# A change to a kernel

A Trainium2 kernel in raw Bass. Each change is traced through the code before it is run; then its result is given, and at the end why.

## The inputs

The reference program's inputs, by name, type and shape:

~~~text
x: float32 [16, 512, 256]
adj: int32 [16, 512, 512]
L0_gnn_Wq: float32 [256, 256]
L0_gnn_Wk: float32 [256, 256]
L0_gnn_Wv: float32 [256, 256]
L0_gnn_Wg: float32 [256, 512]
L0_gnn_bg: float32 [256]
L0_ffn_router_w: float32 [256, 8]
L0_ffn_Wg: float32 [8, 256, 512]
L0_ffn_Wu: float32 [8, 256, 512]
L0_ffn_Wd: float32 [8, 512, 256]
L0_ffn_Sg: float32 [256, 512]
L0_ffn_Su: float32 [256, 512]
L0_ffn_Sd: float32 [512, 256]
~~~

## The kernel

This version passes the check below. Parts that the changes do not touch are left out, as marked.

~~~python
from collections import namedtuple
from contextlib import ExitStack
import concourse.bass as bass
from concourse import mybir
P = 128
F32 = mybir.dt.float32
F32R = mybir.dt.float32r
BF16 = mybir.dt.bfloat16
I32 = mybir.dt.int32
U32 = mybir.dt.uint32
U16 = mybir.dt.uint16
ALU = mybir.AluOpType
ACT = mybir.ActivationFunctionType
AX_X = mybir.AxisListType.X
LN_EPS = 1e-5
MASKED = -1e30
BLOCK = 512
XW = 256 + 4
UNIT_AT = {"L0": 0, "M0": 1, "Q1": 2, "K1": 4, "V0": 6, "V1": 8, "C0": 10, "C1": 11, "R0": 12, "Z0": 14, "Z1": 15, "Z2": 16,
           "Z3": 17, "P0": 18, "P1": 19, "Q0": 22, "K0": 24, "X0": 29, "X1": 30}
HALVES = "QKV"
ACT_AT = {"exp": 5}
DVE_AT = {"choose": 3, "mark": 4, "weigh": 6, "place": 14, "stat": 12, "var": 12, "bias0": 4, "bias1": 16, "gate": (17, 19),
          "x1": (18, 20), "stat2": (19, 21), "var2": 23}
POOL_AT = {"diff": 8, "x1": 10, "rstd": 12, "xn": 13, "rstd2": 24, "xn2": 25}
SCATTER_AT = {16 + j: j for j in range(8)}
SEAM_BANKS = {"L0": 5, "M0": 5, "C0": 4, "C1": 5, "R0": 4, "Z0": 5, "Z1": 4, "Z2": 5, "Z3": 4, "X0": 5, "X1": 4}
LAST_BANKS = {"L0": 5, "M0": 4, "R0": 5}
SEAM_HEAD = 4
SEAM_BEHIND = {"M0": "L0", "C1": "M0", "R0": "C0", "Z0": "C1", "Z1": "R0", "Z2": "Z0", "Z3": "Z1", "X0": "Z2", "X1": "Z3"}
LAST_BEHIND = {"L0": "X0", "M0": "X1", "R0": "L0"}
SEAM_RANKS = 14
SHARED_AT = {21: 0, 24: 1, 27: 2}
FIRST_HIGH, FIRST_LOW = 24, 26
COUNT, SPLIT, TABLES, HALF_TABLES = 7, 8, 9, 10
# ... lines 36 to 54 left out
def attention_phase(nc, sems, held, banks, x, adj, wqkv, wgate, bg, router_w, xn_dram, x1_dram, xt2_dram, xg_dram,
                    ident, msum, xn2, xs, idx, s_scat, region):
    NB, N, D = x.shape
    NT = N // P
    NH = 8
    DK = D // NH
    KF = D // P
    HPT = P // DK
    SCALE = float(DK) ** -0.5
    E = router_w.shape[1]
    TURN = 3
    EXP = 1
    EVAC = 4
    PV = 12
    BACK = 21
    RING = 8
    GRP = 4
    TB_ = 2 * GRP
    HALF = 2 * P
    POS = NH * NT
    if True:
        def sb(name, shape, dt=F32):
            return held.enter_context(nc.sbuf_tensor(name, shape, dt))
        def sem(name):
            return sems.enter_context(nc.semaphore(name))
        S = banks[0:2]
        T = banks[2:4]
        C = banks[4]
        G = banks[5:8]
        QH, QL, KH, KL = range(4)
        SR = 3 * DK
# ... lines 86 to 105 left out
        c_tok = sb("c_tok", [P, NT, D])
        ct_h = sb("ct_h", [P, KF, N], F32R)
        ct_l = sb("ct_l", [P, KF, N], F32R)
        z = sb("z", [P, NT, D])
        diff = sb("diff", [P, NT, D])
        x1 = sb("x1", [P, NT, D])
        xs_meta = f32(xs[:, :, D:XW])
        wg_h = sb("wg_h", [P, 2 * KF, D], F32R)
        wg_l = sb("wg_l", [P, 2 * KF, D], F32R)
        bgt = sb("bgt", [P, D])
        bgh = sb("bgh", [P, D], F32R)
        bg2 = sb("bg2", [P, D], F32R)
        pick2 = sb("pick2", [P, P], F32R)
# ... lines 119 to 182 left out
        s_el = sem("s_el")
        s_rt0 = sem("s_rt0")
        s_lo = sem("s_lo")
        s_half = sem("s_half")
        s_pick = sem("s_pick")
        s_halves = sem("s_halves")
        s_held_pe, s_held_dve, s_held_pool, s_held_sp = (sem(f"s_held_{e}") for e in ("pe", "dve", "pool", "sp"))
        RT_MAX = NT
        RT_IX = RT_MAX + NT
        RT_EF = RT_IX + 1
        RT_OH = RT_EF + 1
        RT_MB = RT_OH + 1
        RT_DL = RT_MB + 1
        RT_MSD = RT_DL + 1
        RT_EA = RT_MSD + 1
        RT_W0 = RT_EA + 1
        RT_W1 = RT_W0 + 3
        RT_MS = RT_W1 + 1
        RT_PICK = RT_MS + 1
        RT_SLOT = RT_PICK + 1
        RT_IDX = RT_SLOT + 1
        RT = RT_IDX
# ... lines 205 to 208 left out
        UNITS = {p: name for name, p in sorted(UNIT_AT.items(), key=lambda x: x[1])}
        ORDER = list(UNITS.values())
        NU = len(ORDER)
        HI = [u for u in ORDER if u[0] in "PQKC"]
        PIECES = {p: [] for p in range(POS)}
        END_AT = {}
# ... lines 215 to 219 left out
        DONE = {p: [u for u in ORDER if END_AT[u] == p] for p in range(POS)}
        def has(b, name, att, pre, post):
            kind = name[0]
            return (late(b) if kind in "RLM" else att if kind == "V" or name in ("Q1", "K1") else
                    post if kind in "CZX" else pre)
        def late(b):
            return b >= 2 if isinstance(b, int) else True
        def unit(b, name):
            return (b + 1) * NU + ORDER.index(name)
        def bank(b, name):
            if b >= NB:
                return banks[(SEAM_BANKS if b == NB else LAST_BANKS)[name]]
            return G[unit(b, name) % 3]
        def hi_index(b, name):
            return (b + 1) * len(HI) + HI.index(name)
        def flags(b):
            return (b + 1) % 2, 0 <= b < NB, b < NB - 1, 1 <= b <= NB
        def behind(b, p, lag, att):
            if p >= lag:
                return b, p - lag, att
            before = att if not isinstance(b, int) else 0 < b <= NB
            return b - 1, p - lag + POS, before
        def tile_of(p):
            return p // 16, p // 8 % 2, p % GRP, 2 * (p // 8 % 2) + p % 8 // GRP
        def pieces(b, p):
            if b == NB and p == UNIT_AT["R0"]:
                return [u for u in PIECES[p] if u[0] != "R0"]
            if b == NB and p == SEAM_RANKS:
                return [("R0", 0, True)] + PIECES[p]
            return PIECES[p]
        def first(b):
            return isinstance(b, int) and b == -1
        def send_head(eng, r, part=range(3)):
            m, j = r // HPT, r % HPT
            for rows in part:
                a, c = [(QH, KH), (QL, KH), (QH, KL)][rows]
                eng.dma_start(f32(stack[DK * rows:DK * rows + DK, r, :, :]),
                              f32(qk[DK * j:DK * j + DK, m, a:c + 1:c - a, :])).then_inc(s_ref[r], 16)
        def sync(sp):
# ... lines 259 to 266 left out
            def refs(batch, unit_done, heads):
                for r in heads:
                    sp.wait_ge(g_free, unit_done)
                    send_head(sp, r)
            def begin(b):
                par, att, pre, post = flags(b)
                B = b + 1
                A = b - 1
# ... lines 275 to 301 left out
            def end(b):
                par, att, pre, post = flags(b)
                B = b + 1
                A = b - 1
# ... lines 306 to 340 left out
        def tensor(pe):
            pe.wait_ge(s_const, 9)
            def split(out, lh, ll, rh, rl, first, last):
                pe.matmul(out, lh, rh, start=first, stop=False)
                pe.matmul(out, lh, rl, start=False, stop=False)
                return pe.matmul(out, ll, rh, start=False, stop=last)
            def turn(out, src, kf):
                for i in range(NT):
                    last = pe.transpose(out[:, P * i:P * i + P], src[:, i, P * kf:P * kf + P], ident[:, :])
                return last
            def do_unit(b, par, name, piece, end):
                B, A = b + 1, b - 1
# ... lines 353 to 423 left out
            def at(b, p):
                par, att, pre, post = flags(b)
                if att:
# ... lines 427 to 433 left out
                    pe.matmul(S[p % 2][:, :], stack[0:SR, hd, 0, P * tq:P * tq + P], stack[0:SR, hd, 1, :],
                              start=True, stop=True).then_inc(s_full, 1)
                eb, ep, was = behind(b, p, TURN, att)
                if was:
# ... lines 438 to 473 left out
        def scalar(act):
            zf = z[:, :, :].rearrange("p i d -> p (i d)")
            df = diff[:, :, :].rearrange("p i d -> p (i d)")
            def evacuate(b, par, name):
                B, A = b + 1, b - 1
# ... lines 479 to 483 left out
                if name[0] == "P":
                    act.activation(xt_h[par][:, k, :], o[:, :], ACT.Copy).then_inc(g_hi, 1)
                elif name[0] in "QK":
                    if name[0] == "Q":
# ... lines 488 to 502 left out
            def second_choice(A):
                act.wait_ge(s_rt, A * RT + RT_DL)
                act.activation(el[:, :], dl[:, :], ACT.Exp).then_inc(s_el, 1)
            def at(b, p):
                par, att, pre, post = flags(b)
                A = b - 1
                if first(b) and p == UNIT_AT["P0"] + 1:
                    act.wait_ge(s_w, 80)
                    act.activation(wqkv_h[:, 0, :], zf[:, 0:3 * D], ACT.Copy).then_inc(s_set, 1)
                    act.activation(wqkv_h[:, 1, :], df[:, 0:3 * D], ACT.Copy).then_inc(s_set, 1)
                if first(b) and p == UNIT_AT["P1"] + 2:
                    act.activation(wg_h[:, :, :], x1[:, :, :], ACT.Copy).then_inc(s_set, 1)
                for name in ["L0"] if b > NB and p == 0 else [] if b > NB and p == 1 else DONE.get(p - 1, []):
                    if name[0] in "RVX":
# ... lines 517 to 527 left out
                if was:
# ... lines 529 to 533 left out
                    act.activation(pt[r][:, j, :, P * (tq % 2):P * (tq % 2) + P],
                                   T[ep % 2][:, :].rearrange("p (k q) -> p k q", q=P),
                                   ACT.Copy).then_inc(t_free, 1)
                eb, ep, was = behind(b, p, EXP, att)
                if was:
# ... lines 539 to 547 left out
                if was and ep % 16 == 0:
                    g = ep // 16
                    act.wait_ge(pv, eb * 4 + 2 * g + 2)
                    if not (isinstance(eb, int) and eb == 0):
                        act.wait_ge(b_full, eb * 2 + g - 1)
                    act.activation(ct[g][:, :], C[:, :], ACT.Copy).then_inc(s_ct, 1)
                if p == ACT_AT["exp"] and late(b):
                    second_choice(b - 2)
# ... lines 556 to 560 left out
        def vector(dve):
# ... lines 562 to 567 left out
            def split_qkv():
                dve.wait_ge(s_set, 3)
                dve.tensor_tensor(wqkv_l[:, 0, :], zf[:, 0:3 * D], f32(wqkv_h[:, 0, :]), ALU.subtract).then_inc(s_lo, 1)
                dve.tensor_tensor(wqkv_l[:, 1, :], df[:, 0:3 * D], f32(wqkv_h[:, 1, :]), ALU.subtract).then_inc(s_lo, 1)
            def prepare():
                dve.memset(msum[:, :], 0.0).then_inc(s_rt0, 1)
                dve.wait_ge(s_const, 9)
                dve.tensor_scalar(xs_meta[:, :, 3], tok_i[:, :], -float(N), None, ALU.add).then_inc(s_rt0, 1)
                dve.tensor_copy(iota_e[:, :], iota_i[:, :]).then_inc(s_rt0, 1)
                dve.wait_ge(s_rt0, 3)
                dve.tensor_scalar(start_e[:, :], iota_e[:, :], float(region), None, ALU.mult).then_inc(s_rt0, 1)
                dve.tensor_copy(bgh[:, :], bgt[:, :]).then_inc(s_set, 1)
                dve.wait_ge(s_pick, 2)
                dve.tensor_copy(rw_wide[:, :, 0:E], rw[:, :, :]).then_inc(s_pick, 1)
                dve.wait_ge(s_set, 5)
                dve.tensor_tensor(wg_l[:, :, :], x1[:, :, :], f32(wg_h[:, :, :]), ALU.subtract).then_inc(s_lo, 1)
                dve.tensor_tensor(bg2[:, :], bgt[:, :], f32(bgh[:, :]), ALU.subtract).then_inc(s_lo, 1)
                dve.wait_ge(s_lo, 4)
                dve.tensor_copy(bg2[0:1, :], bgh[0:1, :]).then_inc(s_lo, 1)
                dve.wait_ge(s_lo, 5)
                dve.wait_ge(s_rt0, 4)
                dve.wait_ge(s_pick, 3)
                dve.nop().then_inc(s_set, 2)
            def scores_mask(b, par, k):
                B = b + 1
                dve.wait_ge(s_adj, B * 32 + 16 * k + 16)
                if not isinstance(b, int) or b >= 1:
                    dve.wait_ge(s_done, b * POS)
                dve.tensor_scalar(bias_q[par][:, 2 * k:2 * k + 2, :], adj_i[:, :, :], 0.0, MASKED,
                                  ALU.is_equal, ALU.mult).then_inc(s_bias, 1)
            def first_batch():
                dve.wait_ge(s_x, 16)
                statistics(xn, stats, s_stat, 0, range(NT))
                variance(stats, mv, vr, s_stat, 0)
                dve.wait_ge(s_rstd, 1)
                for i in range(NT):
                    dve.tensor_scalar(xn[:, i, :], xn[:, i, :], mv[:, i, 0:1], rstd[:, i:i + 1],
                                      ALU.subtract, ALU.mult).then_inc(s_xn, 1)
                scores_mask(-1, 0, 0)
            def low(b, par, name):
                B, A = b + 1, b - 1
# ... lines 609 to 636 left out
            def skip(b, name):
                if name in HI:
                    dve.wait_ge(g_hi, hi_index(b, name) + 1)
                else:
                    dve.wait_ge(g_full, unit(b, name) + 1)
                dve.wait_ge(g_free, unit(b, name))
                dve.nop().then_inc(g_free, 1)
            def statistics(src, st, s, base, tiles):
                if 0 in tiles:
                    dve.wait_ge(s, base)
                for i in tiles:
                    dve.bn_stats(st[:, i, :], src[:, i, :]).then_inc(s, 1)
            def variance(st, m, va, s, base):
                dve.wait_ge(s, base + NT)
                dve.nop().then_inc(s_held_dve, 1)
                for i in range(NT):
                    dve.bn_aggr(m[:, i, :], st[:, i, :]).then_inc(s, 1)
                dve.wait_ge(s, base + 2 * NT)
                dve.tensor_scalar(va[:, :], m[:, :, 1], LN_EPS, None, ALU.add).then_inc(s, 1)
# ... lines 656 to 697 left out
            def weigh(A):
                rt = A * RT
                wv = xs_meta[:, :, 0:2]
                dve.wait_ge(s_el, A + 1)
                dve.wait_ge(s_scat, A * 16 * 2 * NT)
                dve.tensor_scalar(ea[:, :], el[:, :], 1.0, None, ALU.add).then_inc(s_rt, 1)
                dve.wait_ge(s_rt, rt + RT_EA)
                dve.reciprocal(wv[:, :, 0], ea[:, :]).then_inc(s_rt, 1)
                dve.wait_ge(s_rt, rt + RT_W0)
                dve.tensor_copy(xs_meta[:, :, 2], ef[:, :, 0]).then_inc(s_rt, 1)
                dve.tensor_scalar(xs_meta[:, :, 3], xs_meta[:, :, 3], float(N), None, ALU.add).then_inc(s_rt, 1)
                dve.tensor_tensor(wv[:, :, 1], el[:, :], wv[:, :, 0], ALU.mult).then_inc(s_rt, 1)
            def place(b, par):
# ... lines 711 to 724 left out
            def at(b, p):
                par, att, pre, post = flags(b)
                B, A = b + 1, b - 1
# ... lines 728 to 798 left out
        def pool(pool):
            for m in (ident, ident_b):
                pool.memset(m[:, :], 0.0).then_inc(s_const, 1)
            pool.memset(below[:, :], 1.0).then_inc(s_const, 1)
            pool.memset(ones_b[:, :], 1.0).then_inc(s_const, 1)
            pool.memset(mhalf[:, :], -0.5).then_inc(s_half, 1)
            pool.wait_ge(s_const, 4)
            for m in (ident, ident_b):
                pool.affine_select(out=m[:, :], in_=m[:, :], compare_op=ALU.not_equal, fill=1.0, base=0,
                                   pattern=[[-1, P]], channel_multiplier=1).then_inc(s_const, 1)
            pool.affine_select(out=below[:, :], in_=below[:, :], compare_op=ALU.is_gt, fill=0.0, base=0,
                               pattern=[[1, P]], channel_multiplier=-1).then_inc(s_const, 1)
            pool.iota(iota_i[:, :], [[1, E]], base=0, channel_multiplier=0).then_inc(s_const, 1)
# ... lines 812 to 814 left out
            xn2_half = xn2[:, :, :].bitcast(U16).rearrange("p i (d h) -> p i d h", h=2)
            def scatter(A, j):
                if j == 0:
                    pool.wait_ge(s_rt, A * RT + RT_IDX)
                    pool.nop().then_inc(s_held_pool, 1)
                    pool.wait_ge(s_halves, A * 2 + 2)
                i, k = j // 2, j % 2
                pool.indirect_dma_start(
                    out=xg_dram, out_offset=bass.IndirectOffsetOnAxis(ap=idx[:, i, k:k + 1], axis=0),
                    in_=xs[:, i, :], in_offset=None).then_inc(s_scat, 16)
            def at(b, p):
                par, att, pre, post = flags(b)
                B, A = b + 1, b - 1
# ... lines 828 to 857 left out
                if post and p == POOL_AT["xn2"]:
                    pool.wait_ge(s_rstd2, A + 1)
                    if A > 0:
                        pool.wait_ge(g_full, unit(b - 1, "X1") + 1)
                        pool.nop().then_inc(s_held_pool, 1)
                        pool.wait_ge(s_halves, A * 2)
                    for i in range(NT):
                        pool.tensor_scalar(xn2[:, i, :], x1[:, i, :], mv2[:, i, 0:1], rstd2[:, i:i + 1],
                                           ALU.subtract, ALU.mult).then_inc(s_xn2, 1)
                    pool.wait_ge(s_scat, A * 16 * 2 * NT)
                    pool.nop().then_inc(s_held_pool, 1)
                    pool.wait_ge(s_xn2, A * NT + NT)
                    for h in range(2):
                        pool.tensor_copy(xs_half[:, :, D * h:D * h + D], xn2_half[:, :, :, 1 - h]).then_inc(s_halves, 1)
            return at, scatter
        return Attention(sync, tensor, scalar, vector, pool, unit, RT, s_done, t_free, t_full, pv, s_rt, g_full, g_free,
                         s_st, s_ref, s_xnst)
def ffn_phase(nc, sems, held, banks, att, w_dram, xt2_dram, x1_dram, xg_dram, out, ident, msum, s_scat, nb, slots,
              region, experts, inter):
    D = out.shape[1]
    TOKENS = nb * BLOCK
    KF = D // P
    MT = inter // P
    NT = BLOCK // P
    SH = nb
    HB = BLOCK // 2
    NHALF = experts - 1
    NF = ((2 * TOKENS + experts * (HB - 1)) // HB - NHALF) // 2
    NPAIR = NHALF // 2
    NL = NF + NPAIR
    NR = NF + NHALF
    NBLK = SH + NR
    assert NHALF % 2 == 1 and 2 * NF + NHALF == (2 * TOKENS + experts * (HB - 1)) // HB
    GU = 2 * KF * inter
    WC = GU + MT * D
    CH = WC // 3
    assert CH == KF * inter == MT * D
    assert SH % 2 == 0 and NR % 2 == 1 and NT % 2 == 0
    MAXB = TOKENS // BLOCK
    def is_half(r):
        return r in (5, 11, 16, 22, 27, 33) or r == NR - 1
    def tiles(n):
        return NT // 2 if n >= SH and is_half(n - SH) else NT
    def place_of(r):
        halves = sum(is_half(q) for q in range(r))
        return halves if is_half(r) else r - halves
    def acc(r):
        return 16 * sum(tiles(SH + q) for q in range(r))
    assert sum(is_half(r) for r in range(NR)) == NHALF
    W0, W1, WE, WT = range(4)
    UNUSED = experts * region
    if True:
        def sb(name, shape, dt=F32):
            return held.enter_context(nc.sbuf_tensor(name, shape, dt))
        def sem(name):
            return sems.enter_context(nc.semaphore(name))
        GB, UB, TB, OB = banks[0:2], banks[2:4], banks[4:6], banks[6:8]
        raw1 = sb("raw1", [P, WC])
        wh1, wl1 = (sb(name, [P, WC], F32R) for name in ("wh1", "wl1"))
        xh0, xl0 = (sb(name, [P, KF, BLOCK], F32R) for name in ("xh0", "xl0"))
        xb0 = sb("xb0", [P, NT, XW])
        xb1 = sb("xb1", [P, NT, XW])
        xh1, xl1 = (sb(name, [P, KF, BLOCK], F32R) for name in ("xh1", "xl1"))
        ah0, al0 = (sb(name, [P, MT, BLOCK], F32R) for name in ("ah0", "al0"))
        sg = [sb(f"sg{s}", [P, BLOCK]) for s in range(2)]
        am = [sb(f"am{s}", [P, BLOCK]) for s in range(2)]
        ah1, al1 = (sb(name, [P, MT, BLOCK], F32R) for name in ("ah1", "al1"))
        x1b = [sb(f"x1b{s}", [P, NT, D]) for s in range(2)]
# ... lines 926 to 928 left out
        pad = sb("pad", [P, NT, XW])
        padi = sb("padi", [P, NT], I32)
# ... lines 931 to 975 left out
        own = sb("own", [P, 1])
        wa = sb("wa", [P, NT])
        wb = sb("wb", [P, NT])
        RING = 4
        wt = [sb(f"wt{i}", [P, NT]) for i in range(RING)]
        ix = [sb(f"ix{i}", [P, NT], U32) for i in range(RING)]
        xt16 = [sb(f"xt16_{s}", [P, 2 * KF, BLOCK], U16) for s in range(2)]
        xm = [sb(f"xm{s}", [P, NT, XW - D]) for s in range(2)]
        raw0 = sb("raw0", [P, WC])
        wh0, wl0 = (sb(name, [P, WC], F32R) for name in ("wh0", "wl0"))
        raw, wh, wl = [raw0, raw1], [wh0, wh1], [wl0, wl1]
        s_ones = sem("s_ones")
        s_k = sem("s_k")
        s_cnt = sem("s_cnt")
        s_tb = sem("s_tb")
        s_th = sem("s_th")
        s_pad = sem("s_pad")
        s_tail = sem("s_tail")
        s_raws = [sem(f"s_raws{t}") for t in range(3)]
        s_raw = [sem(f"s_raw{s}") for s in range(2)]
        s_xb = [sem(f"s_xb{s}") for s in range(2)]
        s_xt = [sem(f"s_xt{s}") for s in range(2)]
        s_xm = [sem(f"s_xm{s}") for s in range(2)]
        s_word = sem("s_word")
        s_x1b = [sem(f"s_x1b{s}") for s in range(2)]
        s_yb = [sem(f"s_yb{s}") for s in range(2)]
        s_acc = sem("s_acc")
        s_wh = sem("s_wh")
        s_wl = sem("s_wl")
        s_tk = sem("s_tk")
        x_hi = sem("x_hi")
        x_lo = sem("x_lo")
# ... lines 1008 to 1016 left out
        TB_N = 20
        TH_N = 15
        K0 = 9
        K1 = K0 + 8
        TK = 5
        SW = 1
        def flags(n):
            return n % 2, n < SH, None if n == 0 else n <= SH, None if n == NBLK - 1 else n < SH - 1
        def flat(s):
            return xb[s][:, :, :].rearrange("p i w -> p (i w)")[:, 0:KF * BLOCK]
        def parts(n, shared):
            return 0 if shared else (n - SH) * 3 + 3
        def wslot(s, shared):
            return SW if shared else s
        def pool(pool, scatter):
            pool.wait_ge(att.pv, nb * 4)
            pool.memset(fones[:, :], 1.0).then_inc(s_ones, 1)
            pool.iota(ki[:, :], [[BLOCK, MAXB]], base=0, channel_multiplier=0).then_inc(s_k, 1)
            pool.iota(ei[:, :], [[1, experts]], base=0, channel_multiplier=0).then_inc(s_k, 1)
            pool.iota(ji[:, :], [[1, NL]], base=0, channel_multiplier=0).then_inc(s_k, 1)
            pool.iota(padi[:, :], [[P, NT]], base=TOKENS, channel_multiplier=1).then_inc(s_k, 1)
            pool.iota(si[:, :], [[-1, NHALF]], base=NHALF, channel_multiplier=0).then_inc(s_k, 1)
            pool.iota(oi[:, :, :], [[0, NPAIR], [HB, 2]], base=0, channel_multiplier=0).then_inc(s_k, 1)
# ... lines 1040 to 1059 left out
        def sync(sp):
            def run_of(t, n):
                return (t[n * BLOCK:n * BLOCK + BLOCK] if isinstance(n, int) else
                        t[bass.ds(n * BLOCK, BLOCK)]).rearrange("(i p) d -> p i d", i=NT)
            def load_shared(n, s):
                sp.dma_start(flat(s), xt2_dram[n] if isinstance(n, int) else
                             xt2_dram[bass.ds(n, 1)].rearrange("o p c -> p (o c)")).then_inc(s_xb[s], 16)
            def load_x1(n, s):
                sp.dma_start(x1b[s][:, :, :], run_of(x1_dram, n)).then_inc(s_x1b[s], 16)
            def load_weights(n, s):
                r = n - SH
                c = place_of(r)
                e = sp.value_load((htab_e if is_half(r) else tab_e)[0:1, c:c + 1], min_val=0, max_val=experts - 1)
                sp.dma_start(raw[s][:, :], w_dram[bass.ds(e, 1)].rearrange("o p c -> p (o c)")).then_inc(s_raw[s], 16)
            def load_routed(n, s):
                r, tl = n - SH, tiles(n)
                c = place_of(r)
                row = sp.value_load((htab_r if is_half(r) else tab_r)[0:1, c:c + 1], min_val=0,
                                    max_val=UNUSED + (HB if is_half(r) else 0))
                tokens = xg_dram[bass.ds(row, P * tl)]
                sp.dma_start_transpose(xt16[s][:, :, 0:P * tl], tokens.bitcast(U16)[:, 0:2 * D]).then_inc(s_xt[s], 16)
                sp.dma_start(xm[s][:, 0:tl, :], f32(tokens)[:, D:XW].rearrange("(i p) c -> p i c", p=P)
                             ).then_inc(s_xm[s], 16)
            def weights():
                for h in range(len(att.s_ref)):
                    sp.wait_ge(att.s_ref[h], nb * 48)
                for part in range(3):
                    c = slice(CH * part, CH * part + CH)
                    sp.dma_start(raw[SW][:, c], w_dram[experts, :, c]).then_inc(s_raws[part], 16)
            def first():
                sp.wait_ge(att.s_st, (nb - 2) * 32)
                sp.wait_ge(att.s_done, (nb - 1) * slots)
                load_shared(0, 0)
            def second():
                sp.wait_ge(att.s_done, nb * slots)
                load_shared(1, 1)
                sp.wait_ge(att.pv, nb * 4)
                load_x1(0, 0)
                load_x1(1, 1)
            def load_expert(n):
                s = n % 2
                if n == SH - 1:
                    sp.wait_ge(s_tb, TB_N)
                    sp.wait_ge(s_th, TH_N)
                sp.wait_ge(s_wl, 3 if n <= SH else parts(n - 1, False) + 3)
                load_weights(n + 1, 1 - s)
                if n > SH:
                    sp.wait_ge(s_word, (n - SH) * 2)
                    sp.wait_ge(s_tk, (n - SH) * TK)
                sp.nop().then_inc(s_held_sp, 1)
                if n == SH - 1:
                    sp.wait_ge(s_scat, nb * 2 * NT * 16)
                    sp.wait_ge(s_tail, experts * 16)
                    sp.wait_ge(s_pad, 32)
                load_routed(n + 1, 1 - s)
            def body(n):
# ... lines 1116 to 1120 left out
                if after:
                    sp.wait_ge(x_lo, n * KF)
                    sp.nop().then_inc(s_held_sp, 1)
                    load_shared(n + 1, 1 - s)
                if SH - 2 <= n <= NBLK - 3:
                    load_expert(n + 1)
                if n == HALF_TABLES:
                    sp.wait_ge(s_tb, TB_N)
                    sp.dma_start(out[TOKENS:TOKENS + BLOCK].rearrange("(q p) d -> p q d", p=P),
                                 pad[:, :, 0:D]).then_inc(s_pad, 16)
                    sp.dma_start(f32(xg_dram[UNUSED:UNUSED + BLOCK]).rearrange("(q p) d -> p q d", p=P),
                                 pad[:, :, :]).then_inc(s_pad, 16)
                if HALF_TABLES <= n < HALF_TABLES + experts // 2:
                    for e in range(2 * (n - HALF_TABLES), 2 * (n - HALF_TABLES) + 2):
                        row = sp.value_load(ends[0:1, e:e + 1], min_val=0, max_val=(experts - 1) * region + TOKENS)
                        sp.dma_start(f32(xg_dram[bass.ds(row, BLOCK)]).rearrange("(p q) d -> p q d", q=NT),
                                     pad[:, :, :]).then_inc(s_tail, 16)
                if before:
                    for j in range(2):
# ... lines 1140 to 1143 left out
            def end():
                for t in range(2):
                    sp.wait_ge(s_yb[t], SH // 2 * 16)
            return weights, first, second, body, end
        def tensor(pe):
            def split(out_, lh, ll, rh, rl, first, last):
                pe.matmul(out_, lh, rh, start=first, stop=False)
                pe.matmul(out_, lh, rl, start=False, stop=False)
                return pe.matmul(out_, ll, rh, start=False, stop=last)
            def gate_up(n, s, m, shared):
                ws = wslot(s, shared)
                cols = P * tiles(n)
                if m == 0:
                    pe.wait_ge(x_lo, n * 2 + 2)
                if n == 0 and m == 0:
                    pe.wait_ge(att.s_done, nb * slots)
                    pe.wait_ge(att.t_free, nb * slots)
                k0 = n * MT + m
                for w, (bank, free, full) in enumerate([(GB, s_sg, g_full), (UB, s_am, u_full)]):
                    if m == 0:
                        pe.wait_ge(s_wl, parts(n, shared) + 1 + w)
                    if not (isinstance(k0, int) and k0 < 2):
                        pe.wait_ge(free, k0 - 1)
# ... lines 1167 to 1170 left out
                    last.then_inc(full, 1)
            def down(n, s, shared):
                ws = wslot(s, shared)
                pe.wait_ge(s_wl, parts(n, shared) + 3)
                pe.wait_ge(s_al, n * MT + MT)
                for j in range(2):
                    if n == 0:
                        pe.wait_ge(att.g_free, att.unit(nb, "L0"))
                    else:
                        pe.wait_ge(s_y[j], n)
                    for ii in range(tiles(n) // 2):
                        i = tiles(n) // 2 * j + ii
                        for m in range(MT):
                            c = 2 * CH + D * m
                            last = split(OB[j][:, D * ii:D * ii + D], ah[s][:, m, P * i:P * i + P],
                                         al[s][:, m, P * i:P * i + P], wh[ws][:, c:c + D], wl[ws][:, c:c + D],
                                         m == 0, m == MT - 1)
                    last.then_inc(y_full, 1)
            def count_tokens():
                pe.wait_ge(s_ones, 1)
                pe.wait_ge(att.s_rt, nb * att.RT)
                pe.wait_ge(att.g_free, att.unit(nb + 1, "R0") + 1)
                pe.matmul(TB[0][:, 0:experts], fones[:, :], msum[:, :], start=True, stop=True).then_inc(s_cnt, 1)
            def quarter(n, q):
                s, shared, before, after = flags(n)
                if n == COUNT and q == 0:
                    count_tokens()
                gate_up(n, s, q, shared)
                if q == 1:
                    if before is not None:
                        down(n - 1, 1 - s, before)
                if n == NBLK - 1 and q == MT - 1:
                    down(n, s, False)
            return quarter
        def scalar(act):
            def words(n, s):
                tl = P * tiles(n)
                act.wait_ge(s_xt[s], (n - SH - s) * 8 + 16)
                act.wait_ge(x_lo, (n - 1) * KF)
                halves = flat(s).bitcast(U16).rearrange("p (k t h) -> p k t h", k=KF, h=2)
                for h in range(2):
                    act.activation(halves[:, :, 0:tl, 1 - h], xt16[s][:, KF * h:KF * h + KF, 0:tl],
                                   ACT.Copy).then_inc(s_word, 1)
            def high(n, s, shared):
                if shared:
                    act.wait_ge(s_xb[s], (n - s) * 8 + 16)
                else:
                    act.wait_ge(s_word, (n - SH) * 2 + 2)
                if n >= 2:
                    act.wait_ge(u_full, (n - 1) * MT)
                cols = P * tiles(n)
                for k in range(KF):
                    act.activation(xh[s][:, k, 0:cols], flat(s)[:, BLOCK * k:BLOCK * k + cols],
                                   ACT.Copy).then_inc(x_hi, 1)
            def out_(n, s, first):
                act.wait_ge(s_tk, (n - SH) * TK + TK)
                if first:
                    act.wait_ge(s_yb[s], SH // 2 * 16)
                else:
                    act.wait_ge(s_acc, acc(n - 1 - SH))
                for j in range(2):
                    act.wait_ge(y_full, n * 2 + j + 1)
                    for ii in range(tiles(n) // 2):
                        i = tiles(n) // 2 * j + ii
                        last = act.activation(yb[s][:, i, :], OB[j][:, D * ii:D * ii + D], ACT.Copy,
                                              scale=wt[n % RING][:, i:i + 1])
                    last.then_inc(s_y[j], 1)
            def silu(n, s, m):
                k0 = n * MT + m
                cols = P * tiles(n)
                act.wait_ge(g_full, k0 + 1)
                if not (isinstance(k0, int) and k0 < 2):
                    act.wait_ge(s_am, k0 - 1)
                act.activation(sg[m % 2][:, 0:cols], GB[m % 2][:, 0:cols], ACT.Silu).then_inc(s_sg, 1)
                act.wait_ge(s_am, k0 + 1)
                act.activation(ah[s][:, m, 0:cols], am[m % 2][:, 0:cols], ACT.Copy).then_inc(s_ah, 1)
            def prepare(p):
                if p == FIRST_HIGH:
                    high(0, 0, True)
            def quarter(n, q):
                s, shared, before, after = flags(n)
                silu(n, s, q)
                if q == 1:
                    if after is False:
                        words(n + 1, 1 - s)
                    if after is not None:
                        high(n + 1, 1 - s, after)
                    if before is False:
                        out_(n - 1, 1 - s, n <= SH + 2)
                if n == NBLK - 1 and q == MT - 1:
                    out_(n, s, False)
            return prepare, quarter
        def vector(dve):
            step = [0]
            def chain(ins):
                step[0] += 1
                ins.then_inc(s_tb, 1)
                dve.wait_ge(s_tb, step[0])
            def over(a, shape, pattern):
                return a.rearrange(pattern, o=1).to_broadcast(shape)
            def high(s, part):
                c = slice(CH * part, CH * part + CH)
                dve.tensor_copy(wh[s][:, c], raw[s][:, c]).then_inc(s_wh, 1)
            def low(s, part, before):
                dve.wait_ge(s_wh, before + part + 1)
                c = slice(CH * part, CH * part + CH)
                dve.tensor_tensor(wl[s][:, c], raw[s][:, c], f32(wh[s][:, c]), ALU.subtract).then_inc(s_wl, 1)
            def high_routed(n, s, part):
                dve.wait_ge(s_raw[s], (n - SH - s) * 8 + 16)
                if not (isinstance(n, int) and n == SH):
                    if part < 2:
                        dve.wait_ge(u_full, (n - 1) * MT)
                    else:
                        dve.wait_ge(y_full, (n - 1) * 2)
                high(s, part)
            def low_routed(n, s, part):
                low(s, part, parts(n, False))
            def low_x(n, s):
                for k in range(KF):
                    dve.wait_ge(x_hi, n * 2 + k + 1)
                    cols = P * tiles(n)
                    dve.tensor_tensor(xl[s][:, k, 0:cols], flat(s)[:, BLOCK * k:BLOCK * k + cols], f32(xh[s][:, k, 0:cols]), ALU.subtract).then_inc(x_lo, 1)
            def mul(n, s, m):
                k0 = n * MT + m
                dve.wait_ge(u_full, k0 + 1)
                dve.wait_ge(s_sg, k0 + 1)
                if not (isinstance(k0, int) and k0 < 2):
                    dve.wait_ge(s_al, k0 - 1)
                cols = P * tiles(n)
                dve.tensor_tensor(am[m % 2][:, 0:cols], sg[m % 2][:, 0:cols], UB[m % 2][:, 0:cols],
                                  ALU.mult).then_inc(s_am, 1)
                dve.wait_ge(s_ah, k0 + 1)
                dve.tensor_tensor(al[s][:, m, 0:cols], am[m % 2][:, 0:cols], f32(ah[s][:, m, 0:cols]),
                                  ALU.subtract).then_inc(s_al, 1)
            def out_shared(n, s):
                dve.wait_ge(s_x1b[s], (n - s) * 8 + 16)
                if not isinstance(n, int) or n >= 2:
                    dve.wait_ge(s_yb[s], (n - s) * 8)
                for j in range(2):
                    dve.wait_ge(y_full, n * 2 + j + 1)
                    dve.tensor_tensor(yb[s][:, 2 * j:2 * j + 2, :], OB[j][:, :].rearrange("p (i d) -> p i d", d=D),
                                      x1b[s][:, 2 * j:2 * j + 2, :], ALU.add).then_inc(s_y[j], 1)
            def take(n, s):
# ... lines 1314 to 1322 left out
                dve.tensor_copy(own[:, :], (hef if is_half(r) else tef)[:, c:c + 1]).then_inc(s_tk, 1)
                dve.tensor_copy(ix[n % RING][:, 0:tl], xm[s][:, 0:tl, WT]).then_inc(s_tk, 1)
                dve.wait_ge(s_tk, t0 + 2)
                dve.scalar_tensor_tensor(out=wa[:, 0:tl], in0=xm[s][:, 0:tl, WE], scalar=own[:, 0:1],
                                         in1=xm[s][:, 0:tl, W0], op0=ALU.is_equal, op1=ALU.mult).then_inc(s_tk, 1)
                dve.scalar_tensor_tensor(out=wb[:, 0:tl], in0=xm[s][:, 0:tl, WE], scalar=own[:, 0:1],
                                         in1=xm[s][:, 0:tl, W1], op0=ALU.not_equal, op1=ALU.mult).then_inc(s_tk, 1)
                dve.wait_ge(s_tk, t0 + 4)
                dve.tensor_tensor(wt[n % RING][:, 0:tl], wa[:, 0:tl], wb[:, 0:tl], ALU.add).then_inc(s_tk, 1)
            def count_blocks():
                dve.memset(pad[:, :, :], 0.0).then_inc(s_k, 1)
                dve.memset(px[:, :], 0.0).then_inc(s_k, 1)
                dve.memset(pr[:, :], float(UNUSED)).then_inc(s_k, 1)
                dve.wait_ge(s_k, K0)
                dve.tensor_copy(kf_[:, :], ki[:, :]).then_inc(s_k, 1)
                dve.tensor_scalar(kh_[:, :], ki[:, :], float(HB), None, ALU.add).then_inc(s_k, 1)
                dve.tensor_copy(sf[:, :], si[:, :]).then_inc(s_k, 1)
                dve.tensor_copy(of[:, :, :], oi[:, :, :]).then_inc(s_k, 1)
                dve.tensor_copy(ef[:, :], ei[:, :]).then_inc(s_k, 1)
                dve.tensor_copy(jf[:, :], ji[:, :]).then_inc(s_k, 1)
                dve.tensor_copy(pad[:, :, D + WT], padi[:, :]).then_inc(s_k, 1)
                dve.memset(ones_e[:, :], 1.0).then_inc(s_k, 1)
                dve.wait_ge(s_k, K1)
                dve.tensor_scalar(est[:, :], ef[:, :], float(region), None, ALU.mult).then_inc(s_k, 1)
                dve.tensor_scalar(jr[:, :], jf[:, :], float(BLOCK), None, ALU.mult).then_inc(s_k, 1)
                dve.wait_ge(s_k, K1 + 2)
                dve.wait_ge(s_cnt, 1)
                chain(dve.tensor_copy(cnt[:, :], TB[0][:, 0:experts]))
                def count_over(limits, result):
                    chain(dve.tensor_tensor(cmp[:, :, :], over(cnt[:, :], [P, experts, MAXB], "p (e o) -> p e o"),
                                            over(limits[:, :], [P, experts, MAXB], "p (o k) -> p o k"), ALU.is_gt))
                    chain(dve.tensor_reduce(result[:, :], cmp[:, :, :], AX_X, ALU.add))
                count_over(kf_, nblk)
                count_over(kh_, full)
            def split_blocks():
                chain(dve.tensor_tensor(odd[:, :], nblk[:, :], full[:, :], ALU.subtract))
                chain(dve.tensor_tensor_scan(rank[:, :], ones_e[:, :], odd[:, :], 0.0, ALU.mult, ALU.add))
                chain(dve.scalar_tensor_tensor(out=lone[:, :], in0=rank[:, :], scalar=float(NHALF), in1=odd[:, :],
                                               op0=ALU.is_le, op1=ALU.mult))
                chain(dve.tensor_tensor(full[:, :], nblk[:, :], lone[:, :], ALU.subtract))
                chain(dve.tensor_tensor_scan(cum[:, :], ones_e[:, :], full[:, :], 0.0, ALU.mult, ALU.add))
                chain(dve.tensor_tensor(base[:, :], cum[:, :], full[:, :], ALU.subtract))
                chain(dve.scalar_tensor_tensor(out=shift[:, :], in0=base[:, :], scalar=float(BLOCK), in1=est[:, :],
                                               op0=ALU.mult, op1=ALU.subtract))
            def locate_blocks():
                jb = over(jf[:, :], [P, NL, experts], "p (j o) -> p j o")
                dve.tensor_tensor(ge0[:, :, :], jb, over(base[:, :], [P, NL, experts], "p (o e) -> p o e"),
                                  ALU.is_ge).then_inc(s_k, 1)
                chain(dve.tensor_tensor(ge1[:, :, :], jb, over(cum[:, :], [P, NL, experts], "p (o e) -> p o e"),
                                        ALU.is_ge))
                dve.wait_ge(s_k, K1 + 3)
                chain(dve.tensor_tensor(ge0[:, :, :], ge0[:, :, :], ge1[:, :, :], ALU.subtract))
                chain(dve.tensor_tensor(rows[:, :, :], over(jr[:, :], [P, NL, experts], "p (j o) -> p j o"),
                                        over(shift[:, :], [P, NL, experts], "p (o e) -> p o e"), ALU.subtract))
# ... lines 1377 to 1423 left out
            def prepare(p):
                if p in SHARED_AT:
                    part = SHARED_AT[p]
                    if part == 0:
                        dve.wait_ge(att.g_full, att.unit(nb - 1, "V1") + 1)
                        dve.wait_ge(att.s_xnst, nb * 16)
                    dve.wait_ge(s_raws[part], 16)
                    high(SW, part)
                    low(SW, part, 0)
                if p == FIRST_LOW:
                    low_x(0, 0)
            def quarter(n, q):
                s, shared, before, after = flags(n)
                if n == 0 and q == 0:
                    dve.wait_ge(att.t_full, nb * slots)
                if q == 0 and after is False:
                    for part in range(2):
                        high_routed(n + 1, 1 - s, part)
                        low_routed(n + 1, 1 - s, part)
                mul(n, s, q)
                if q == 1:
                    if n == COUNT:
                        count_blocks()
                    if n == SPLIT:
                        split_blocks()
                        locate_blocks()
                    if n == TABLES:
                        tables()
                    if n == HALF_TABLES:
                        half_tables()
                    if after is not None:
                        low_x(n + 1, 1 - s)
                    if after is False:
                        take(n + 1, 1 - s)
                        high_routed(n + 1, 1 - s, 2)
                        low_routed(n + 1, 1 - s, 2)
                    if before:
                        out_shared(n - 1, 1 - s)
            return prepare, quarter
        return Experts(sync, tensor, scalar, vector, pool, NBLK)
def f32(t):
    return t.bitcast(F32)
def program(nc, x, adj, wqkv, wgate, bg, router_w, w_all, out):
    nb, n, d = x.shape
    experts = router_w.shape[1]
    inter = w_all.shape[2] * P // (3 * d)
    tokens = nb * n
    region = tokens + BLOCK
    assert XW == d + 4 and n == BLOCK
    xn_dram = nc.dram_tensor("xn_dram", (tokens, d), F32, kind="Internal").ap()
    x1_dram = nc.dram_tensor("x1_dram", (tokens, d), F32, kind="Internal").ap()
    xt2_dram = nc.dram_tensor("xt2_dram", (nb, P, n * d // P), F32, kind="Internal").ap()
    xg_dram = nc.dram_tensor("xg_dram", (experts * region + BLOCK, XW), I32, kind="Internal").ap()
    with ExitStack() as ctx:
        def sb(name, shape, dt=F32):
            return ctx.enter_context(nc.sbuf_tensor(name, shape, dt))
# ... lines 1480 to 1482 left out
        xs = sb("xs", [P, n // P, XW], I32)
        idx = sb("idx", [P, n // P, 2], U32)
        banks = [ctx.enter_context(nc.psum_tensor(f"bank{i}", [P, 512], F32)) for i in range(8)]
        s_scat = ctx.enter_context(nc.semaphore("s_scat"))
# ... lines 1487 to 1515 left out
            def _(pe):
                seam(nb, slots, ffn.count, att.tensor(pe), ffn.tensor(pe))
            @block.scalar
            def _(act):
                slot = att.scalar(act)
                prepare, step = ffn.scalar(act)
                seam(nb, slots, ffn.count, slot, step, prepare)
            @block.vector
            def _(dve):
                slot = att.vector(dve)
                prepare, step = ffn.vector(dve)
                seam(nb, slots, ffn.count, slot, step, prepare)
            @block.gpsimd
            def _(pool):
                slot, scatter = att.pool(pool)
                for b in range(-1, nb + 2):
                    for p in range(slots):
                        slot(b, p)
                ffn.pool(pool, scatter)
def kernel(x, adj, L0_gnn_Wq, L0_gnn_Wk, L0_gnn_Wv, L0_gnn_Wg, L0_gnn_bg, L0_ffn_router_w,
# ... lines 1536 to 1539 left out
    def rows(w):
        w = np.asarray(w)
        e, k, n = w.shape
        return w.reshape(e, k // P, P, n).transpose(0, 2, 1, 3).reshape(e, P, k // P * n)
# ... lines 1544 to 1555 left out
    for name, a in arrays.items():
        a = np.ascontiguousarray(a)
        in_map[f"in_{name}"] = a
        args.append(nc.dram_tensor(f"in_{name}", a.shape, mybir.dt.from_np(a.dtype), kind="ExternalInput").ap())
    nb, n, d = arrays["x"].shape
    out = nc.dram_tensor("out_x", (nb * n + BLOCK, d), F32, kind="ExternalOutput").ap()
# ... lines 1562 to 1565 left out
~~~

## The check

Each version is built for the chip and then run in the instruction-level simulator with its race detector on. The run must end, and the outputs must be finite and agree with the reference within bounds. A version can fail by a data race, a semaphore race, a deadlock, NaN or inf, wrong values, a read of memory that it has not written, or a refusal by the build. The simulator fills memory that was never written with NaN and refuses most reads of bytes that still belong to an earlier tile.

## Change 1, to the kernel above

~~~diff
--- before.py
+++ after.py
@@ -15,7 +15,7 @@
 LN_EPS = 1e-5
 MASKED = -1e30
 BLOCK = 512
-XW = 256 + 4
+XW = 256 + 8
 UNIT_AT = {"L0": 0, "M0": 1, "Q1": 2, "K1": 4, "V0": 6, "V1": 8, "C0": 10, "C1": 11, "R0": 12, "Z0": 14, "Z1": 15, "Z2": 16,
            "Z3": 17, "P0": 18, "P1": 19, "Q0": 22, "K0": 24, "X0": 29, "X1": 30}
 HALVES = "QKV"
@@ -109,7 +109,7 @@
         z = sb("z", [P, NT, D])
         diff = sb("diff", [P, NT, D])
         x1 = sb("x1", [P, NT, D])
-        xs_meta = f32(xs[:, :, D:XW])
+        xs_meta = f32(xs[:, :, XW - 4:XW])
         wg_h = sb("wg_h", [P, 2 * KF, D], F32R)
         wg_l = sb("wg_l", [P, 2 * KF, D], F32R)
         bgt = sb("bgt", [P, D])
@@ -186,6 +186,7 @@
         s_half = sem("s_half")
         s_pick = sem("s_pick")
         s_halves = sem("s_halves")
+        s_gap = sem("s_gap")
         s_held_pe, s_held_dve, s_held_pool, s_held_sp = (sem(f"s_held_{e}") for e in ("pe", "dve", "pool", "sp"))
         RT_MAX = NT
         RT_IX = RT_MAX + NT
@@ -802,6 +803,7 @@
             pool.memset(below[:, :], 1.0).then_inc(s_const, 1)
             pool.memset(ones_b[:, :], 1.0).then_inc(s_const, 1)
             pool.memset(mhalf[:, :], -0.5).then_inc(s_half, 1)
+            pool.memset(f32(xs[:, :, D // 2:XW // 2]), 0.0).then_inc(s_gap, 1)
             pool.wait_ge(s_const, 4)
             for m in (ident, ident_b):
                 pool.affine_select(out=m[:, :], in_=m[:, :], compare_op=ALU.not_equal, fill=1.0, base=0,
@@ -818,6 +820,7 @@
                     pool.wait_ge(s_rt, A * RT + RT_IDX)
                     pool.nop().then_inc(s_held_pool, 1)
                     pool.wait_ge(s_halves, A * 2 + 2)
+                    pool.wait_ge(s_gap, 1)
                 i, k = j // 2, j % 2
                 pool.indirect_dma_start(
                     out=xg_dram, out_offset=bass.IndirectOffsetOnAxis(ap=idx[:, i, k:k + 1], axis=0),
@@ -868,7 +871,7 @@
                     pool.nop().then_inc(s_held_pool, 1)
                     pool.wait_ge(s_xn2, A * NT + NT)
                     for h in range(2):
-                        pool.tensor_copy(xs_half[:, :, D * h:D * h + D], xn2_half[:, :, :, 1 - h]).then_inc(s_halves, 1)
+                        pool.tensor_copy(xs_half[:, :, XW * h:XW * h + D], xn2_half[:, :, :, h]).then_inc(s_halves, 1)
             return at, scatter
         return Attention(sync, tensor, scalar, vector, pool, unit, RT, s_done, t_free, t_full, pv, s_rt, g_full, g_free,
                          s_st, s_ref, s_xnst)
@@ -915,8 +918,8 @@
         raw1 = sb("raw1", [P, WC])
         wh1, wl1 = (sb(name, [P, WC], F32R) for name in ("wh1", "wl1"))
         xh0, xl0 = (sb(name, [P, KF, BLOCK], F32R) for name in ("xh0", "xl0"))
-        xb0 = sb("xb0", [P, NT, XW])
-        xb1 = sb("xb1", [P, NT, XW])
+        xb0 = sb("xb0", [P, NT, D])
+        xb1 = sb("xb1", [P, NT, D])
         xh1, xl1 = (sb(name, [P, KF, BLOCK], F32R) for name in ("xh1", "xl1"))
         ah0, al0 = (sb(name, [P, MT, BLOCK], F32R) for name in ("ah0", "al0"))
         sg = [sb(f"sg{s}", [P, BLOCK]) for s in range(2)]
@@ -979,8 +982,7 @@
         RING = 4
         wt = [sb(f"wt{i}", [P, NT]) for i in range(RING)]
         ix = [sb(f"ix{i}", [P, NT], U32) for i in range(RING)]
-        xt16 = [sb(f"xt16_{s}", [P, 2 * KF, BLOCK], U16) for s in range(2)]
-        xm = [sb(f"xm{s}", [P, NT, XW - D]) for s in range(2)]
+        xm = [sb(f"xm{s}", [P, NT, 4]) for s in range(2)]
         raw0 = sb("raw0", [P, WC])
         wh0, wl0 = (sb(name, [P, WC], F32R) for name in ("wh0", "wl0"))
         raw, wh, wl = [raw0, raw1], [wh0, wh1], [wl0, wl1]
@@ -994,9 +996,7 @@
         s_raws = [sem(f"s_raws{t}") for t in range(3)]
         s_raw = [sem(f"s_raw{s}") for s in range(2)]
         s_xb = [sem(f"s_xb{s}") for s in range(2)]
-        s_xt = [sem(f"s_xt{s}") for s in range(2)]
         s_xm = [sem(f"s_xm{s}") for s in range(2)]
-        s_word = sem("s_word")
         s_x1b = [sem(f"s_x1b{s}") for s in range(2)]
         s_yb = [sem(f"s_yb{s}") for s in range(2)]
         s_acc = sem("s_acc")
@@ -1077,8 +1077,10 @@
                 row = sp.value_load((htab_r if is_half(r) else tab_r)[0:1, c:c + 1], min_val=0,
                                     max_val=UNUSED + (HB if is_half(r) else 0))
                 tokens = xg_dram[bass.ds(row, P * tl)]
-                sp.dma_start_transpose(xt16[s][:, :, 0:P * tl], tokens.bitcast(U16)[:, 0:2 * D]).then_inc(s_xt[s], 16)
-                sp.dma_start(xm[s][:, 0:tl, :], f32(tokens)[:, D:XW].rearrange("(i p) c -> p i c", p=P)
+                halves = tokens.bitcast(U16).rearrange("t (h c) -> (t h) c", h=2)
+                words = flat(s).bitcast(U16).rearrange("p (k w) -> p k w", k=KF)
+                sp.dma_start_transpose(words[:, :, 0:2 * P * tl], halves[:, 0:D]).then_inc(s_xb[s], 16)
+                sp.dma_start(xm[s][:, 0:tl, :], f32(tokens)[:, XW - 4:XW].rearrange("(i p) c -> p i c", p=P)
                              ).then_inc(s_xm[s], 16)
             def weights():
                 for h in range(len(att.s_ref)):
@@ -1103,8 +1105,8 @@
                     sp.wait_ge(s_th, TH_N)
                 sp.wait_ge(s_wl, 3 if n <= SH else parts(n - 1, False) + 3)
                 load_weights(n + 1, 1 - s)
+                sp.wait_ge(x_lo, n * KF)
                 if n > SH:
-                    sp.wait_ge(s_word, (n - SH) * 2)
                     sp.wait_ge(s_tk, (n - SH) * TK)
                 sp.nop().then_inc(s_held_sp, 1)
                 if n == SH - 1:
@@ -1203,19 +1205,8 @@
                     down(n, s, False)
             return quarter
         def scalar(act):
-            def words(n, s):
-                tl = P * tiles(n)
-                act.wait_ge(s_xt[s], (n - SH - s) * 8 + 16)
-                act.wait_ge(x_lo, (n - 1) * KF)
-                halves = flat(s).bitcast(U16).rearrange("p (k t h) -> p k t h", k=KF, h=2)
-                for h in range(2):
-                    act.activation(halves[:, :, 0:tl, 1 - h], xt16[s][:, KF * h:KF * h + KF, 0:tl],
-                                   ACT.Copy).then_inc(s_word, 1)
-            def high(n, s, shared):
-                if shared:
-                    act.wait_ge(s_xb[s], (n - s) * 8 + 16)
-                else:
-                    act.wait_ge(s_word, (n - SH) * 2 + 2)
+            def high(n, s):
+                act.wait_ge(s_xb[s], (n - s) * 8 + 16)
                 if n >= 2:
                     act.wait_ge(u_full, (n - 1) * MT)
                 cols = P * tiles(n)
@@ -1246,15 +1237,13 @@
                 act.activation(ah[s][:, m, 0:cols], am[m % 2][:, 0:cols], ACT.Copy).then_inc(s_ah, 1)
             def prepare(p):
                 if p == FIRST_HIGH:
-                    high(0, 0, True)
+                    high(0, 0)
             def quarter(n, q):
                 s, shared, before, after = flags(n)
                 silu(n, s, q)
                 if q == 1:
-                    if after is False:
-                        words(n + 1, 1 - s)
                     if after is not None:
-                        high(n + 1, 1 - s, after)
+                        high(n + 1, 1 - s)
                     if before is False:
                         out_(n - 1, 1 - s, n <= SH + 2)
                 if n == NBLK - 1 and q == MT - 1:
@@ -1340,7 +1329,7 @@
                 dve.tensor_copy(of[:, :, :], oi[:, :, :]).then_inc(s_k, 1)
                 dve.tensor_copy(ef[:, :], ei[:, :]).then_inc(s_k, 1)
                 dve.tensor_copy(jf[:, :], ji[:, :]).then_inc(s_k, 1)
-                dve.tensor_copy(pad[:, :, D + WT], padi[:, :]).then_inc(s_k, 1)
+                dve.tensor_copy(pad[:, :, XW - 4 + WT], padi[:, :]).then_inc(s_k, 1)
                 dve.memset(ones_e[:, :], 1.0).then_inc(s_k, 1)
                 dve.wait_ge(s_k, K1)
                 dve.tensor_scalar(est[:, :], ef[:, :], float(region), None, ALU.mult).then_inc(s_k, 1)
@@ -1469,7 +1458,7 @@
     inter = w_all.shape[2] * P // (3 * d)
     tokens = nb * n
     region = tokens + BLOCK
-    assert XW == d + 4 and n == BLOCK
+    assert XW == d + 8 and n == BLOCK
     xn_dram = nc.dram_tensor("xn_dram", (tokens, d), F32, kind="Internal").ap()
     x1_dram = nc.dram_tensor("x1_dram", (tokens, d), F32, kind="Internal").ap()
     xt2_dram = nc.dram_tensor("xt2_dram", (nb, P, n * d // P), F32, kind="Internal").ap()
~~~

### Trace

1. Hunks in order.
- `XW` goes from 260 to 264. It sizes rows of `xs`, `pad` and `xg_dram`.
- `xs_meta` moves to words 260..263.
- New semaphore `s_gap`.
- New Pool memset of `xs` words `D // 2:XW // 2`, incrementing `s_gap`.
- `scatter` waits `s_gap >= 1` at `j == 0`.
- Pool copies go to u16 columns `XW * h`, from half `h` instead of `1 - h`.
- `xb0`, `xb1` shrink to `[P, NT, D]`.
- `xt16` is removed; `xm` stays 4 wide.
- `s_xt`, `s_word` are removed.
- `load_routed` transposes straight into `flat(s)` on `s_xb[s]`; `xm` reads words 260..263.
- `load_expert` gains `x_lo >= n * KF` and loses the `s_word` wait.
- ScalarE `words` is removed; `high` always waits on `s_xb[s]`; two call sites follow.
- The token column of `pad` moves to `XW - 4 + WT`.
- The assert becomes `XW == d + 8`.

2. Numbers. D = 256, KF = 2, NT = 4, HB = 256. `NHALF` = 7 (six listed places plus `NR - 1`), so experts = 8. The `s_tail` DMAs are issued in bodies 10..13 and waited for in body SH-2, so SH >= 16. With nb = 16: NF = 32, NR = 39, NBLK = 55. These are the working values.

3. Is every word of an `xs` row written before the scatter reads `xs[:, i, :]`? A row is 264 words, or 528 u16.
- h = 0 writes u16 0..255, words 0..127.
- The memset covers words 128..131.
- h = 1 writes u16 264..519, words 132..259.
- `xs_meta` covers words 260..263, written by `weigh` and `prepare` under that name.

The four ranges tile the row without overlap, so the memset shares no byte with the copies or with the VectorE writes. The scatter is held by `s_rt`, `s_halves >= A * 2 + 2` and `pool.wait_ge(s_gap, 1)`. `s_gap` has a single increment, so only one event meets that wait. The memset is fp32 into SBUF on GpSimd, 4-byte aligned. Its neighbours are other memsets, and it does not count into `s_const` (waits at 4 and 9). The definition of `xs_half`, and so whether it reaches column 519, is left out.

4. Does the transpose rebuild the fp32 values? `halves` views a token row as two rows of 264 u16; the token step 528 is twice 264, so `(t h)` merges. `halves[:, 0:256]` has 2·128·tl rows: 1024 for a full block, 512 for a half block.

`flat(s)` is 1024 fp32, exactly `NT * D` of the shrunken `xb`, or 2048 u16. `words` is `[128, 2, 1024]`. The mapping is fixed by how the removed `words` read the old transpose: source column 128k + p lands at partition p, slab k. Source row 2t + h becomes free index 2t + h.

So u16 2t of slab k is `xn2_half[..., 0]` of feature 128k + p, and u16 2t + 1 is half 1. The fp32 word `flat[p, 512k + t]` gets its halves in the order they had in `xn2`. `high` and `low_x` read `flat(s)[:, BLOCK * k:BLOCK * k + cols]`. For tl = 2 that is 256 words, the 512 u16 written per slab, so no stale column is read.

5. Is the operand legal? The Trainium skill, DMA: Bandwidth & Descriptors, asks for a HWDGE queue, an SBUF destination, a 2-byte dtype, a partition multiple of 16 and 32-byte SBUF alignment. The issuer is SP, the destination is SBUF, elements are u16, and 128, 512 and 1024 are multiples of 16. Slab 1 starts 2048 bytes in. `xs` grows by 64 bytes and `xb0` is 4096 bytes, both multiples of 32. All printed transposes come from SP, one stream. The Trainium skill does not say whether a limit on 1024 source rows exists.

6. Does `s_xb[s]` count right once shared and routed loads share it? SH is even, so block n uses slot n % 2 throughout, with one 16-increment per block.
- n = 0 waits 16; n = 15 waits 14·8 + 16 = 128, the eighth load of slot 1.
- n = 16 waits 144, the ninth load of slot 0 and the first transpose.
- n = 17 waits 144 on slot 1; n = 54 waits 448 = 28 loads.

Loads of blocks 16..54 come from `load_expert(15..53)`, matching `SH - 2 <= n <= NBLK - 3`. Whether the next increment on a slot follows the wait for the previous one is what step 7 tests.

7. Can the transpose overwrite `xb` while it is read? The removed block carried `act.wait_ge(x_lo, (n - 1) * KF)`. `load_expert(n)` writes block n+1 into the slot last used by block n-1. `low_x(n - 1)` brings `x_lo` to 2n, and the new line is `sp.wait_ge(x_lo, n * KF)`.
- n = 15: 30, end of `low_x(14)`, slot 0.
- n = 16: 32, end of `low_x(15)`, slot 1.
- n = 30: 60. n = 53: 106, end of `low_x(52)`.

Each `low_x` step first waits `x_hi >= n * 2 + k + 1`, so the ScalarE reads of that slot and its earlier `s_xb` wait precede these counts. One DMA per slot semaphore is in flight at a time. The other removed waits, `s_xt` and `s_word`, guarded only `xt16` and the copies out of it. `xm` keeps `s_tk >= (n - SH) * TK`.

8. Does the new SP wait close a cycle?
- Body 14: `load_shared(15)` already waits `x_lo >= 28`; `load_expert(15)` now waits 30. `low_x(14)` runs in VectorE quarter (13, 1) and needs `high(14)`, whose load left in body 13.
- Body 15: the wait is 32. `low_x(15)` in quarter (14, 1) needs the load issued in body 14. Ahead of it on VectorE is `out_shared(12)`, waiting `s_yb >= 96`, six stores of blocks 0..10 from earlier bodies. The `x1b` loads of the body are left out.
- n > 16: the existing `s_tk` wait needs `take(n - 1)`, which follows `low_x(n - 1)` in the VectorE queue, so no later event is asked for.

On ScalarE, `high(n + 1)` waits on a transpose issued in body n-1, at the place where `words` waited on the same DMA. Every producer is issued before its waiter.

9. Padding rows. `pad` is zeroed whole, and `WT` = 3 puts the token index at word 263. `xm` reads words 260..263, so `xm[..., WT]` is word 263, and `xs_meta[:, :, 3]` is the same word. Zero rows transpose to 0.0. The largest half-block read, `UNUSED + 256` plus 256 rows, ends at the last row of `xg_dram`.

10. Space and addresses. `xs` and `pad` grow 64 bytes each, the two `xb` lose 64 each, and `xt16` frees 8192 bytes, so the total of the FFN phase falls. FFN tensors from `xh1` to `pad` move down by 64 bytes, and `raw0`, `wh0`, `wl0` by about 8 KiB. The waits on `att.s_done`, `att.pv` and `att.s_ref` guard early FFN writes. How the two phases share addresses is in left-out lines of `program` and of the attention allocations, so no overlap can be computed.

11. Weighing. The printed lines show no unwritten read, no count mismatch, no cycle and no swapped half. The riskiest new access is the transpose into `xb`. It is closed against earlier readers by `sp.wait_ge(x_lo, n * KF)` and against later ones by `act.wait_ge(s_xb[s], (n - s) * 8 + 16)`. Still open, in order of meeting: the width of `xs_half` and the 1024-row transpose at build time, then shifted addresses at the seam. None is shown to fail. The forecast is a pass.

Verdict before the run: it passes the check (chance of passing: 72 in 100).

### Result

The version passed the check.

## Why change 1 passed

A near version read memory that it had not written, or went out of bounds:

~~~text
RuntimeError: Attempt to read data for sbuf tensor xs (id: 9) accessed memory that's partially uninitialized
~~~

From that version to this one:

~~~diff
--- before.py
+++ after.py
@@ -187,4 +187,5 @@
         s_pick = sem("s_pick")
         s_halves = sem("s_halves")
+        s_gap = sem("s_gap")
         s_held_pe, s_held_dve, s_held_pool, s_held_sp = (sem(f"s_held_{e}") for e in ("pe", "dve", "pool", "sp"))
         RT_MAX = NT
@@ -803,4 +804,5 @@
             pool.memset(ones_b[:, :], 1.0).then_inc(s_const, 1)
             pool.memset(mhalf[:, :], -0.5).then_inc(s_half, 1)
+            pool.memset(f32(xs[:, :, D // 2:XW // 2]), 0.0).then_inc(s_gap, 1)
             pool.wait_ge(s_const, 4)
             for m in (ident, ident_b):
@@ -819,4 +821,5 @@
                     pool.nop().then_inc(s_held_pool, 1)
                     pool.wait_ge(s_halves, A * 2 + 2)
+                    pool.wait_ge(s_gap, 1)
                 i, k = j // 2, j % 2
                 pool.indirect_dma_start(
~~~

The weakest place was the row of `xs`. The scatter reads the whole row, `in_=xs[:, i, :]`, which is now 264 words. The Pool copies `xs_half[:, :, XW * h:XW * h + D]` write u16 columns 0..255 and 264..519, that is words 0..127 and 132..259. `xs_meta` holds words 260..263. Words 128..131 have no writer among these lines; in the earlier kernel the halves lay side by side at `D * h` and the 260-word row had no gap.

The rule comes from the check and the message: a DMA's read of SBUF bytes never written is refused, even when no output uses them. The near version lacked `pool.memset(f32(xs[:, :, D // 2:XW // 2]), 0.0)` and stopped with "sbuf tensor xs ... partially uninitialized". The message does not name the reader; it is likely the first `indirect_dma_start` in `scatter`. The memset covers exactly words 128..131, and `pool.wait_ge(s_gap, 1)` holds the scatter until it completes. A version with the memset but without the wait: not run.

No printed later line reads the gap: the transpose takes `halves[:, 0:D]` and `xm` takes words 260..263, so on a chip those words likely would not reach an output (not run). The write into `xb` is ordered by `sp.wait_ge(x_lo, n * KF)`.

The trace in hindsight. The forecast was right. Step 3 decided it: words 0..127, 128..131, 132..259 and 260..263 tile the row. Step 11 ranked the transpose into `xb` as riskiest, while the near run failed on the gap. Step 8 holds: `out_shared(12)` in quarter (13, 1) precedes `low_x(15)`, and its "six stores of blocks 0..10" are those of the six even blocks, which use slot 0. Step 3 is false in "Its neighbours are other memsets": a memset comes before the new one, but `pool.wait_ge(s_const, 4)` and the `affine_select` lines follow it. Steps 2, 6, 7, 8 and 10 rested on an assumed nb = 16 or on left-out lines, as did the `xs_half` width in step 3. The pass settles that width, the 1024-row transpose and the shifted addresses, for build and simulator only.

To carry over. When a change widens or re-spaces a row that a DMA copies whole, add up the column ranges of all writers and check that they cover the row. Any filler write needs to be covered by a completion wait or an explicit drain before that DMA.
